# A change to a kernel

A Trainium2 kernel in Tile for eight cores. Each change is traced through the code before it is run; then its result is given, and at the end why.

## The inputs

From the reference program:

~~~python
kernel_name = 'mk_seq_preln_d2_jaxref_r8_2ea513'
~~~

The reference program's inputs, by name, type and shape, before any split over the cores:

~~~text
L0_attn_x: bfloat16 [2, 1024, 128]
L0_attn_Wg: bfloat16 [128, 128]
L0_attn_bg: bfloat16 [128]
L0_attn_Wv: bfloat16 [128, 128]
L0_attn_bv: bfloat16 [128]
L0_attn_Wd: bfloat16 [128, 128]
L0_attn_bd: bfloat16 [128]
L0_ffn_norm_scale: bfloat16 [128]
L0_ffn_w_router: bfloat16 [8, 128]
L0_ffn_w_up: bfloat16 [8, 512, 128]
L0_ffn_w_down: bfloat16 [8, 128, 256]
L1_attn_Wqkv: bfloat16 [1536, 128]
L1_attn_Wo: bfloat16 [128, 512]
L1_ffn_Wr: bfloat16 [128, 8]
L1_ffn_br: bfloat16 [8]
L1_ffn_W1: bfloat16 [8, 128, 512]
L1_ffn_b1: bfloat16 [8, 512]
L1_ffn_W2: bfloat16 [8, 512, 128]
L1_ffn_b2: bfloat16 [8, 128]
~~~

## The kernel

This version passes the check below.

~~~python
import numpy as np
import ml_dtypes
from contextlib import ExitStack
from concourse import mybir
import concourse.bass as bass
F32 = mybir.dt.float32
BF = mybir.dt.bfloat16
U32 = mybir.dt.uint32
ACT = mybir.ActivationFunctionType
ALU = mybir.AluOpType
AX = mybir.AxisListType
ENG = mybir.EngineType
G8 = [list(range(8))]
ALL = ("core_a", "core_b", "hbm")
def input_shard_spec():
    return {
        "L0_attn_x": ("core_a", ("core_b", "hbm"), None),
        "L0_ffn_w_up": (ALL, None, None),
        "L0_ffn_w_down": (ALL, None, None),
        "L1_attn_Wqkv": (ALL, None),
    }
def _const_bf():
    ident = np.eye(128)
    tri = np.triu(np.ones((128, 128)))
    T, D = 1024, 64
    pos = np.arange(T, dtype=np.float32)[:, None]
    div = np.exp(np.arange(0, D, 2, dtype=np.float32) * np.float32(-np.log(10000.0) / D))
    ang = pos * div
    pe = np.stack([np.sin(ang), np.cos(ang)], axis=-1).reshape(T, D)
    peT = np.concatenate([pe.T, pe.T], axis=0)
    a = np.concatenate([ident, 0.5 * ident, tri], axis=1).astype(ml_dtypes.bfloat16)
    return a, peT.astype(ml_dtypes.bfloat16)
def _core_table():
    t = np.zeros((8, 24), np.float32)
    for r in range(8):
        for s in range(8):
            m = 1.0 if (s // 4 == r // 4 and s > r) else 0.0
            t[r, s] = m
            t[r, 8 + s] = 1.0 - m
            t[r, 16 + s] = 1.0 if s // 4 == r // 4 else 0.0
    return t
def kernel(tc, ins, outs):
    with ExitStack() as es:
        es.enter_context(tc.manual_schedule(engines={ENG.PE, ENG.Activation, ENG.DVE}))
        _body(tc, ins, outs, es)
def _body(tc, ins, outs, es):
    nc = tc.nc
    P = es.enter_context(tc.sbuf_pool(name="sb", bufs=1))
    W2 = es.enter_context(tc.sbuf_pool(name="rot", bufs=3))
    cbf, pet = _const_bf()
    cbf_d = nc.inline_tensor(cbf, name="cbf")
    pet_d = nc.inline_tensor(pet, name="pet")
    ct_d = nc.inline_tensor(_core_table(), name="ctab")
    x = P.tile([128, 2, 128], BF, name="x")
    nc.sync.dma_start(out=x[:], in_=ins["L0_attn_x"].rearrange("b (p t) d -> p (b t) d", t=2))
    wup = P.tile([128, 2, 2, 128], BF, name="wup")
    nc.sync.dma_start(out=wup[:], in_=ins["L0_ffn_w_up"].rearrange("o (g p j) d -> p (o g) j d", g=2, p=128))
    cb = P.tile([128, 384], BF, name="cb")
    nc.sync.dma_start(out=cb[:], in_=cbf_d[:, :])
    wg3 = P.tile([128, 3, 128], BF, name="wg3")
    brow = P.tile([1, 4, 128], BF, name="brow")
    for i, k in enumerate(["L0_attn_bd", "L0_attn_bg", "L0_attn_bv"]):
        nc.gpsimd.dma_start(out=brow[:, i, :], in_=ins[k][:].unsqueeze(0))
    for i, k in enumerate(["L0_attn_Wd", "L0_attn_Wg", "L0_attn_Wv"]):
        nc.sync.dma_start(out=wg3[:, i, :], in_=ins[k][:, :])
    wdn = P.tile([128, 256], BF, name="wdn")
    nc.sync.dma_start(out=wdn[:], in_=ins["L0_ffn_w_down"].rearrange("o d f -> (o d) f"))
    pid = nc.gpsimd.partition_id()
    ct = P.tile([128, 24], F32, name="ct")
    nc.gpsimd.dma_start(out=ct[:], in_=ct_d[bass.ds(pid, 1), :].to_broadcast([128, 24]))
    nc.sync.dma_start(out=brow[:, 3, :], in_=ins["L0_ffn_norm_scale"][:].unsqueeze(0))
    wr0 = P.tile([8, 128], BF, name="wr0")
    nc.sync.dma_start(out=wr0[:], in_=ins["L0_ffn_w_router"][:, :])
    wqkv = P.tile([96, 2, 128], BF, name="wqkv")
    nc.sync.dma_start(out=wqkv[:], in_=ins["L1_attn_Wqkv"].rearrange("(p j) d -> p j d", j=2))
    wo = P.tile([128, 512], BF, name="wo")
    nc.sync.dma_start(out=wo[:], in_=ins["L1_attn_Wo"][:, :])
    wr1 = P.tile([128, 8], BF, name="wr1")
    nc.sync.dma_start(out=wr1[:], in_=ins["L1_ffn_Wr"][:, :])
    br1 = P.tile([1, 8], BF, name="br1")
    nc.sync.dma_start(out=br1[:], in_=ins["L1_ffn_br"][:].unsqueeze(0))
    b1r = P.tile([8, 512], BF, name="b1r")
    nc.sync.dma_start(out=b1r[:], in_=ins["L1_ffn_b1"][:, :])
    b2r = P.tile([1, 8, 128], BF, name="b2r")
    nc.sync.dma_start(out=b2r[:], in_=ins["L1_ffn_b2"][:, :].unsqueeze(0))
    pe = P.tile([128, 1024], BF, name="pe")
    w1 = P.tile([128, 8, 512], BF, name="w1")
    w2 = P.tile([128, 8, 4, 128], BF, name="w2")
    ident = cb[:, 0:128]
    hident = cb[:, 128:256]
    tri = cb[:, 256:384]
    eps5 = P.tile([128, 1], F32, name="eps5")
    nc.vector.memset(eps5[:], 1e-5)
    eps11 = P.tile([128, 1], F32, name="eps11")
    nc.vector.memset(eps11[:], 1e-11)
    ones = P.tile([128, 1], BF, name="ones")
    nc.vector.memset(ones[:], 1.0)
    orow = P.tile([1, 128], BF, name="orow")
    nc.vector.memset(orow[:], 1.0)
    hrow = P.tile([1, 1], BF, name="hrow")
    nc.vector.memset(hrow[:], 0.5)
    qrt = P.tile([1, 1], BF, name="qrt")
    nc.vector.memset(qrt[:], 0.25)
    zeros = P.tile([128, 256], BF, name="zeros")
    nc.vector.memset(zeros[:], 0.0)
    wz = P.tile([128, 512], BF, name="wz")
    nc.vector.memset(wz[:], 0.0)
    iot = P.tile([128, 8], F32, name="iot")
    for e in range(8):
        nc.vector.memset(iot[:, e : e + 1], float(e))
    Q = P.tile([128, 1024], BF, name="Q")
    KZ = [P.tile([128, 1024], BF, name="KZ%d" % b) for b in range(2)]
    V = P.tile([128, 16, 65], BF, name="V")
    junk = P.tile([128, 4], F32, name="junk")
    def preload(fn, after):
        nc.scalar.activation(junk[:, 0:1], after, fn, scale=0.0)
    def stats(src, tag):
        st = P.tile([128, 2, 6], F32, name="st" + tag)
        mv = P.tile([128, 2, 2], F32, name="mv" + tag)
        for t in range(2):
            nc.vector.bn_stats(st[:, t, :], src[:, t, :])
        for t in range(2):
            nc.vector.bn_aggr(mv[:, t, :], st[:, t, :])
        return mv
    def root(mv, tag, eps, scale=1.0):
        sd = P.tile([128, 2], F32, name="sd" + tag)
        nc.scalar.activation(sd[:], mv[:, :, 1], ACT.Sqrt, bias=eps[:], scale=scale)
        return sd
    def inv(sd, tag):
        rs = P.tile([128, 2], F32, name="rs" + tag)
        nc.vector.reciprocal(rs[:], sd[:])
        return rs
    def normalize(dst, src, mv, rs, eng=None):
        for t in range(2):
            (eng or nc.vector).tensor_scalar(dst[:, t, :], src[:, t, :], mv[:, t, 0:1], rs[:, t : t + 1], ALU.subtract, ALU.mult)
    def flip2(ps, src):
        for t in range(2):
            nc.tensor.transpose(ps[:, t, :], src[:, t, :], ident)
    with tc.psum_pool(name="psA", bufs=1) as pa:
        pwm = pa.tile([128, 256], F32, name="pwm")
        def warm(n, cols=256, to=None):
            for _ in range(n):
                nc.tensor.matmul((pwm if to is None else to)[:, 0:cols], lhsT=wz[:, 0:128], rhs=wz[:, 0:cols], start=True, stop=True)
        preload(ACT.Sqrt, eps5[:])
        mvA = stats(x, "A")
        sdA = root(mvA, "A", eps5)
        preload(ACT.Silu, sdA[:, 0:1])
        rsA = inv(sdA, "A")
        xa = P.tile([128, 2, 128], BF, name="xa")
        normalize(xa, x, mvA, rsA)
        pw = pa.tile([128, 4, 128], BF, name="pw", tag="pw")
        for g in range(2):
            for j in range(2):
                nc.tensor.transpose(pw[:, g * 2 + j, :], wup[:, g, j, :], ident)
        wmu = P.tile([128, 512], BF, name="wmu")
        nc.scalar.copy(wmu[:], pw[:].rearrange("p a b -> p (a b)"))
        wall = P.tile([128, 8, 512], BF, name="wall")
        with tc.collective(replica_groups=G8, shared_outs=[wall[:]], sems=1) as cc:
            n = cc.remote_dma_broadcast_einops(wall[:], wmu[:], remote_sem=cc.sems[0], repeat="R p f -> S p R f")
            cc.wait_inc(cc.sems[0], n, acquire=[wall[:]])
        ptA = pa.tile([128, 2, 128], BF, name="ptA", tag="pt")
        flip2(ptA, xa)
        xaT = P.tile([128, 256], BF, name="xaT")
        nc.vector.tensor_copy(xaT[:].rearrange("d (p t) -> d t p", t=2), ptA[:])
        pb = pa.tile([128, 4], F32, name="pb", tag="pb")
        for i, r in enumerate((hrow, hrow, orow)):
            nc.tensor.matmul(pb[:, i : i + 1], lhsT=brow[:, i, :], rhs=r[:, 0:1], start=True, stop=True)
        bcol = P.tile([128, 3], F32, name="bcol")
        nc.vector.tensor_copy(bcol[:], pb[:, 0:3])
        gts = []
        pg3 = []
        for i in range(3):
            pg = pa.tile([128, 256], F32, name="pg%d" % i)
            nc.tensor.matmul(pg[:], lhsT=wg3[:, i, :], rhs=xaT[:], start=True, stop=True)
            pg3.append(pg)
        for i, sc in enumerate((0.5, 0.5, 1.0)):
            tg = P.tile([128, 256], F32 if i == 0 else BF, name="tg%d" % i)
            nc.scalar.activation(tg[:], pg3[i][:], ACT.Tanh, bias=bcol[:, i : i + 1], scale=sc)
            gts.append(tg)
        td, tg, tv = gts
        preload(ACT.Sqrt, tv[:, 0:1])
        pwd = pa.tile([128, 2, 128], BF, name="pwd", tag="pt")
        for j in range(2):
            nc.tensor.transpose(pwd[:, j, :], wdn[:].rearrange("d (p j) -> d j p", j=2)[:, j, :], ident)
        wmd = P.tile([128, 256], BF, name="wmd")
        nc.vector.tensor_copy(wmd[:], pwd[:].rearrange("p a b -> p (a b)"))
        a = P.tile([128, 256], F32, name="a")
        nc.vector.tensor_scalar(a[:], td[:], 0.499, 0.5, ALU.mult, ALU.add)
        Pp = P.tile([128, 256], BF, name="Pp")
        nc.vector.tensor_tensor_scan(Pp[:], a[:], zeros[:], 1.0, ALU.mult, ALU.add)
        xs = P.tile([128, 256], BF, name="xs")
        nc.vector.scalar_tensor_tensor(xs[:], tg[:], 1.0, tv[:], ALU.add, ALU.mult)
        ssrc = P.tile([128, 8, 2], F32, name="ssrc")
        nc.vector.scalar_tensor_tensor(ssrc[:, :, 0], ct[:, 0:8], Pp[:, 255:256], ct[:, 8:16], ALU.mult, ALU.add)
        hl = P.tile([128, 256], BF, name="hl")
        nc.vector.tensor_tensor_scan(hl[:], a[:], xs[:], 0.0, ALU.mult, ALU.add)
        nc.vector.tensor_scalar(ssrc[:, :, 1], ct[:, 0:8], hl[:, 255:256], None, ALU.mult)
        srcv = P.tile([128, 8, 2], F32, name="srcv")
        with tc.collective(replica_groups=G8, shared_outs=[srcv[:]], sems=1) as cc:
            n = cc.remote_dma_broadcast_einops(srcv[:], ssrc[:], remote_sem=cc.sems[0], rearrange="R p S c -> S p R c")
            cc.wait_inc(cc.sems[0], n, acquire=[srcv[:]])
        wdall = P.tile([128, 8, 256], BF, name="wdall")
        with tc.collective(replica_groups=G8, shared_outs=[wdall[:]], sems=1) as cc:
            n = cc.remote_dma_broadcast_einops(wdall[:], wmd[:], remote_sem=cc.sems[0], repeat="R p f -> S p R f")
            cc.wait_inc(cc.sems[0], n, acquire=[wdall[:]])
        po = pa.tile([64, 8, 128], BF, name="po", tag="pw")
        for h in range(8):
            nc.tensor.transpose(po[:, h, :], wo[:, h * 64 : h * 64 + 64], ident)
        pq = pa.tile([128, 2, 96], BF, name="pq", tag="pt")
        for j in range(2):
            nc.tensor.transpose(pq[:, j, :], wqkv[:, j, :], ident[0:96, 0:96])
        woT = P.tile([64, 8, 128], BF, name="woT")
        nc.vector.tensor_copy(woT[:], po[:])
        px = pa.tile([128, 2, 128], F32, name="px", tag="pg0")
        hlv = hl[:].rearrange("e (p t) -> e t p", t=2)
        ppv = Pp[:].rearrange("e (p t) -> e t p", t=2)
        for t in range(2):
            nc.tensor.matmul(px[:, t, :], lhsT=hlv[:, t, :], rhs=hident, start=(t == 0), stop=False)
        hin = P.tile([128, 8], F32, name="hin")
        hini = nc.vector.tensor_tensor_scan(hin[:], srcv[:, :, 0], srcv[:, :, 1], 0.0, ALU.mult, ALU.add)
        for wdst, wsrc in (
            (pe[:], pet_d[:, :]),
            (w1[:], ins["L1_ffn_W1"].rearrange("e d f -> d e f")),
            (w2[:], ins["L1_ffn_W2"].rearrange("e (p j) d -> p e j d", j=4)),
        ):
            dma = nc.sync.dma_start(out=wdst, in_=wsrc)
            tc.add_manual_dep(dma.ins, hini.ins.name, mybir.DependencyInfo(mybir.DependencyClass.Sync, mybir.DependencyReason.DATA), reason="bulk load after the scan exchange")
        dg = P.tile([128, 128], BF, name="dg")
        nc.vector.tensor_scalar(dg[:], hident, hin[:, 7:8], None, ALU.mult)
        for t in range(2):
            nc.tensor.matmul(px[:, t, :], lhsT=ppv[:, t, :], rhs=dg[:], start=False, stop=(t == 1))
        x1 = P.tile([128, 2, 128], F32, name="x1")
        nc.vector.tensor_tensor(x1[:], px[:], x[:], ALU.add)
        pm = pa.tile([128, 48], BF, name="pm", tag="pb")
        nc.tensor.transpose(pm[:, 0:8], wr0[:], ident[0:8, 0:8])
        for j in range(4):
            nc.tensor.transpose(pm[:, 8 + 8 * j : 16 + 8 * j], b1r[:].rearrange("e (p j) -> e j p", j=4)[:, j, :], ident[0:8, 0:8])
        pns = pa.tile([128, 1], F32, name="pns", tag="pg1")
        nc.tensor.matmul(pns[:], lhsT=brow[:, 3, :], rhs=orow[:, 0:1], start=True, stop=True)
        warm(12)
        mvB = stats(x1, "B")
        sdX = root(mvB, "X", eps11, scale=1.0 + 1e-6)
        sdB = root(mvB, "B", eps5)
        preload(ACT.Silu, sdB[:, 0:1])
        wqkT = P.tile([128, 192], BF, name="wqkT")
        nc.vector.tensor_copy(wqkT[:].rearrange("d (p j) -> d j p", j=2), pq[:])
        rsX = inv(sdX, "X")
        xn = P.tile([128, 2, 128], BF, name="xn")
        normalize(xn, x1, mvB, rsX)
        ptB = pa.tile([128, 2, 128], BF, name="ptB", tag="pt")
        flip2(ptB, xn)
        rsB = inv(sdB, "B")
        nscol = P.tile([128, 1], F32, name="nscol")
        nc.vector.tensor_copy(nscol[:], pns[:])
        wrT = P.tile([128, 8], BF, name="wrT")
        nc.vector.tensor_copy(wrT[:], pm[:, 0:8])
        xnT = P.tile([128, 2, 128], BF, name="xnT")
        nc.vector.tensor_scalar(xnT[:], ptB[:], nscol[:], None, ALU.mult)
        psr = pa.tile([128, 2, 8], F32, name="psr", tag="pg1")
        for t in range(2):
            nc.tensor.matmul(psr[:, t, :], lhsT=xnT[:, t, :], rhs=wrT[:], start=True, stop=True)
        mx = P.tile([128, 2, 8], F32, name="mx")
        ix = P.tile([128, 2, 8], U32, name="ix")
        rsc = P.tile([128, 2, 8], F32, name="rsc")
        nc.vector.tensor_copy(rsc[:], psr[:])
        for t in range(2):
            nc.vector.max(mx[:, t, :], rsc[:, t, :])
        dl = P.tile([128, 2], F32, name="dl")
        nc.vector.tensor_tensor(dl[:], mx[:, :, 0], mx[:, :, 1], ALU.subtract)
        for t in range(2):
            nc.vector.max_index(ix[:, t, :], mx[:, t, :], rsc[:, t, :])
        b1T = P.tile([128, 4, 8], F32, name="b1T")
        nc.vector.tensor_copy(b1T[:].rearrange("p j e -> p (j e)"), pm[:, 8:40])
        wr1f = P.tile([128, 8], F32, name="wr1f")
        nc.vector.tensor_scalar(wr1f[:], wr1[:], 1.0 / 1024.0, None, ALU.mult)
        tdl = P.tile([128, 2], F32, name="tdl")
        ixf = P.tile([128, 2, 8], F32, name="ixf")
        wt = P.tile([128, 2, 2], F32, name="wt")
        oh = P.tile([128, 2, 2, 8], F32, name="oh")
        we = P.tile([128, 2, 8], F32, name="we")
        nc.vector.tensor_copy(ixf[:], ix[:])
        for k in range(2):
            nc.vector.tensor_tensor(oh[:, k], iot[:].unsqueeze(1).to_broadcast([128, 2, 8]), ixf[:, :, k : k + 1].to_broadcast([128, 2, 8]), ALU.is_equal)
        def router_tail():
            nc.scalar.activation(tdl[:], dl[:], ACT.Tanh, scale=0.5)
            nc.gpsimd.tensor_scalar(wt[:, 0, :], tdl[:], 0.5, 0.5, ALU.mult, ALU.add)
            nc.gpsimd.tensor_scalar(wt[:, 1, :], tdl[:], -0.5, 0.5, ALU.mult, ALU.add)
            for k in range(2):
                nc.gpsimd.tensor_tensor(oh[:, k], oh[:, k], wt[:, k, :].unsqueeze(2).to_broadcast([128, 2, 8]), ALU.mult)
            nc.gpsimd.tensor_tensor(we[:], oh[:, 0], oh[:, 1], ALU.add)
    base = P.tile([128, 2, 128], F32, name="base")
    with tc.psum_pool(name="psB", bufs=1, reuse_waits="tile") as pb_:
        pacc = pb_.tile([128, 2, 128], F32, name="pacc")
        xnTf = xnT[:].rearrange("d t p -> d (t p)")
        def up(e):
            pg = pb_.tile([128, 2, 256], F32, name="pgt", tag="pgt", bufs=3)
            pu = pb_.tile([128, 2, 256], F32, name="pu", tag="pu", bufs=2)
            for j in range(2):
                nc.tensor.matmul(pg[:, j, :], lhsT=wall[:, e, (2 + j) * 128 : (3 + j) * 128], rhs=xnTf, start=True, stop=True)
            for j in range(2):
                nc.tensor.matmul(pu[:, j, :], lhsT=wall[:, e, j * 128 : (j + 1) * 128], rhs=xnTf, start=True, stop=True)
            sg = W2.tile([128, 2, 256], BF, name="sg", bufs=4)
            nc.scalar.activation(sg[:], pg[:], ACT.Silu)
            return pu, sg
        def glu(pu, sg):
            h = W2.tile([128, 2, 256], BF, name="h", bufs=4)
            nc.vector.tensor_tensor(h[:], pu[:], sg[:], ALU.mult)
            return h
        def down(e, h):
            py = pb_.tile([128, 2, 128], F32, name="py", tag="py", bufs=2)
            for t in range(2):
                for j in range(2):
                    nc.tensor.matmul(py[:, t, :], lhsT=h[:, j, t * 128 : (t + 1) * 128], rhs=wdall[:, e, j * 128 : (j + 1) * 128], start=(j == 0), stop=(j == 1))
            return py
        def scale(e, py):
            y = W2.tile([128, 2, 128], BF, name="y", bufs=4)
            for t in range(2):
                if t == 1 and e in (1, 2, 4, 5, 7):
                    nc.vector.tensor_scalar(y[:, t, :], py[:, t, :], we[:, t, e : e + 1], None, ALU.mult)
                else:
                    nc.scalar.activation(y[:, t, :], py[:, t, :], ACT.Copy, scale=we[:, t, e : e + 1])
            return y
        def acc(e, y):
            nc.tensor.matmul(pacc[:].rearrange("p t d -> p (t d)"), lhsT=ident, rhs=y[:].rearrange("p t d -> p (t d)"), start=(e == 0), stop=(e == 7))
        us, hs, pys, ys = {}, {}, {}, {}
        for s in range(11):
            if s < 8:
                us[s] = up(s)
            if s == 0:
                router_tail()
                normalize(base, x1, mvB, rsB, eng=nc.gpsimd)
                nc.gpsimd.tensor_tensor(base[:], base[:], x1[:], ALU.add)
            if 1 <= s < 9:
                hs[s - 1] = glu(*us[s - 1])
                pys[s - 1] = down(s - 1, hs[s - 1])
            if 2 <= s < 10:
                ys[s - 2] = scale(s - 2, pys[s - 2])
            if s >= 3:
                acc(s - 3, ys[s - 3])
        x2 = P.tile([128, 2, 128], F32, name="x2")
        nc.vector.tensor_tensor(x2[:], pacc[:], base[:], ALU.add)
    preload(ACT.Sqrt, ys[7][:, 0, 0:1])
    nc.gpsimd.memset(KZ[0][64:128, :], 0.0)
    nc.gpsimd.memset(KZ[1][0:64, :], 0.0)
    nc.gpsimd.memset(V[:, :, 64:65], 1.0)
    xall = P.tile([128, 8, 256], BF, name="xall")
    xcT = P.tile([128, 256], BF, name="xcT")
    mvC = stats(x2, "C")
    sdC = root(mvC, "C", eps5)
    preload(ACT.Exp, sdC[:, 0:1])
    rsC = inv(sdC, "C")
    xc = P.tile([128, 2, 128], BF, name="xc")
    normalize(xc, x2, mvC, rsC)
    attT = P.tile([64, 2, 1024], BF, name="attT")
    arx = P.tile([64, 8, 256], BF, name="arx")
    with tc.psum_pool(name="psC", bufs=2, reuse_waits="tile") as pc:
        pwc = pc.tile([128, 512], F32, name="pwc", tag="po")
        ptC = pc.tile([128, 2, 128], BF, name="ptC", tag="pt2")
        warm(10, to=pwc)
        flip2(ptC, xc)
        nc.vector.tensor_copy(xcT[:].rearrange("d (p t) -> d t p", t=2), ptC[:])
        with tc.collective(replica_groups=G8, shared_outs=[xall[:]], sems=1) as cc:
            n = cc.remote_dma_broadcast_einops(xall[:], xcT[:], remote_sem=cc.sems[0], repeat="R p f -> S p R f")
            cc.wait_inc(cc.sems[0], n, acquire=[xall[:]])
        warm(12, to=pwc)
        xf = xall[:].rearrange("d r c -> d (r c)")
        def proj(pk, w0, c):
            nc.tensor.matmul(pk, lhsT=ident, rhs=pe[:, c * 512 : c * 512 + 512], start=True, stop=False)
            for b in range(2):
                nc.tensor.matmul(pk[b * 64 : b * 64 + 64, :], lhsT=wqkT[:, w0 : w0 + 64], rhs=xf[:, b * 1024 + c * 512 : b * 1024 + c * 512 + 512], start=False, stop=True)
        def vproj(b):
            pv = pc.tile([128, 8, 64], F32, name="pv", tag="po")
            for i in range(8):
                nc.tensor.matmul(pv[:, i, :], lhsT=xf[:, b * 1024 + i * 128 : b * 1024 + (i + 1) * 128], rhs=wqkT[:, 128:192], start=True, stop=True)
            nc.vector.tensor_copy(V[:, b * 8 : b * 8 + 8, 0:64], pv[:])
        kk = pc.tile([128, 1024], F32, name="kk", tag="ps")
        qq = pc.tile([128, 1024], F32, name="qq", tag="ps")
        q0 = pc.tile([128, 512], F32, name="q0", tag="pt2")
        proj(kk[:, 0:512], 64, 0)
        proj(qq[:, 0:512], 0, 1)
        proj(kk[:, 512:1024], 64, 1)
        proj(q0[:], 0, 0)
        nc.scalar.copy(KZ[0][0:64, 0:512], kk[0:64, 0:512])
        nc.vector.tensor_copy(Q[:, 512:1024], qq[:, 0:512])
        nc.scalar.copy(KZ[0][0:64, 512:1024], kk[0:64, 512:1024])
        nc.vector.tensor_copy(KZ[1][64:128, 0:512], kk[64:128, 0:512])
        nc.vector.tensor_copy(KZ[1][64:128, 512:1024], kk[64:128, 512:1024])
        vproj(0)
        vproj(1)
        units = [(qt, b) for qt in range(7, -1, -1) for b in range(2)]
        sps = {}
        pts = {}
        pos = {}
        def scores(u):
            qt, b = units[u]
            ps = pc.tile([128, 1024], F32, name="ps", tag="ps")
            for kt in range(qt + 1):
                nc.tensor.matmul(ps[:, kt * 128 : kt * 128 + 128], lhsT=KZ[b][:, kt * 128 : kt * 128 + 128], rhs=Q[:, qt * 128 : qt * 128 + 128], start=True, stop=True)
            sps[u] = ps
        def expo(u):
            qt, b = units[u]
            ps = sps.pop(u)
            W = (qt + 1) * 128
            pt_ = W2.tile([128, 1024], BF, name="PT", bufs=4)
            nc.scalar.activation(pt_[:, 0:W], ps[:, 0:W], ACT.Exp, scale=0.125)
            nc.vector.tensor_tensor(pt_[:, W - 128 : W], pt_[:, W - 128 : W], tri, ALU.mult)
            pts[u] = pt_
        def attend(u):
            qt, b = units[u]
            pt_ = pts.pop(u)
            if b == 0:
                pos[qt] = pc.tile([128, 2, 65], F32, name="po", tag="po")
            o = pos[qt]
            for kt in range(qt + 1):
                nc.tensor.matmul(o[:, b, :], lhsT=pt_[:, kt * 128 : kt * 128 + 128], rhs=V[:, b * 8 + kt, :], start=(kt == 0), stop=(kt == qt))
        def fin(qt):
            o = pos.pop(qt)
            rden = W2.tile([128, 2], F32, name="rden")
            nc.vector.reciprocal(rden[:], o[:, :, 64])
            att = W2.tile([128, 2, 64], BF, name="att")
            nc.vector.tensor_tensor(att[:], o[:, :, 0:64], rden[:].unsqueeze(2).to_broadcast([128, 2, 64]), ALU.mult)
            return att
        def flip(qt, att):
            pt2 = pc.tile([64, 2, 128], BF, name="pt2", tag="pt2")
            for b in range(2):
                nc.tensor.transpose(pt2[:, b, :], att[:, b, :], ident)
            nc.vector.tensor_copy(attT[:, :, qt * 128 : qt * 128 + 128], pt2[:])
        scores(0)
        scores(1)
        atts = {}
        for u in range(16):
            expo(u)
            if u == 0:
                nc.vector.tensor_copy(Q[:, 0:512], q0[:])
            if u + 2 < 16:
                scores(u + 2)
            if u >= 1:
                attend(u - 1)
            if u >= 2 and u % 2 == 0:
                atts[units[u - 1][0]] = fin(units[u - 1][0])
            if u >= 3 and u % 2 == 1:
                flip(units[u - 2][0], atts[units[u - 2][0]])
        attend(15)
        preload(ACT.Sqrt, rsC[:, 0:1])
        flip(0, fin(0))
        with tc.collective(replica_groups=G8, shared_outs=[arx[:]], sems=1) as cc:
            n = cc.remote_dma_broadcast_einops(arx[:], attT[:].rearrange("f b (s c) -> f (b s) c", s=4), remote_sem=cc.sems[0], rearrange="R f S c -> S f R c")
            cc.wait_inc(cc.sems[0], n, acquire=[arx[:]])
    with tc.psum_pool(name="psD", bufs=1, reuse_waits="tile") as pd:
        pwd_ = pd.tile([128, 256], F32, name="pwd_")
        pp_ = pd.tile([128, 2, 128], F32, name="pp_")
        warm(9, to=pwd_)
        arv = arx[:].rearrange("f r (p t) -> f r t p", t=2)
        for t in range(2):
            for h in range(8):
                nc.tensor.matmul(pp_[:, t, :], lhsT=arv[:, h, t, :], rhs=woT[:, h, :], start=(h == 0), stop=(h == 7))
        warm(10, to=pwd_)
        x3 = P.tile([128, 2, 128], F32, name="x3")
        nc.vector.tensor_tensor(x3[:], pp_[:], x2[:], ALU.add)
        mvD = stats(x3, "D")
        sdD = root(mvD, "D", eps5)
        rsD = inv(sdD, "D")
        xh = P.tile([128, 2, 128], BF, name="xh")
        normalize(xh, x3, mvD, rsD)
        pxs = pd.tile([128, 1], F32, name="pxs")
        for t in range(2):
            nc.tensor.matmul(pxs[:], lhsT=xh[:, t, :], rhs=ones[:], start=(t == 0), stop=(t == 1))
        xsum = P.tile([128, 1], F32, name="xsum")
        nc.vector.tensor_copy(xsum[:], pxs[:])
        psc = pd.tile([1, 8], F32, name="psc")
        nc.tensor.matmul(psc[:], lhsT=qrt[:], rhs=br1[:], start=True, stop=False)
        ptD = pd.tile([128, 2, 128], BF, name="ptD")
        flip2(ptD, xh)
        nc.tensor.matmul(psc[:], lhsT=xsum[:], rhs=wr1f[:], start=False, stop=True)
        scs = P.tile([1, 8, 8], F32, name="scs")
        nc.vector.tensor_tensor(scs[:], psc[:].unsqueeze(1).to_broadcast([1, 8, 8]), ct[0:1, 16:24].unsqueeze(2).to_broadcast([1, 8, 8]), ALU.mult)
        scr = P.tile([1, 8, 8], F32, name="scr")
        with tc.collective(replica_groups=G8, shared_outs=[scr[:]], sems=1) as cc:
            n = cc.remote_dma_broadcast_einops(scr[:], scs[:], remote_sem=cc.sems[0], rearrange="R p S e -> S p R e")
            cc.wait_inc(cc.sems[0], n, acquire=[scr[:]])
        warm(10, to=pwd_)
        xhT = P.tile([128, 2, 128], BF, name="xhT")
        nc.vector.tensor_copy(xhT[:], ptD[:])
        sc = P.tile([1, 8], F32, name="sc")
        nc.vector.reduce_sum(sc[:], scr[:].rearrange("p r e -> p e r"), axis=AX.X)
        mx1 = P.tile([1, 8], F32, name="mx1")
        ix1 = P.tile([1, 8], U32, name="ix1")
        nc.vector.max(mx1[:], sc[:])
        nc.vector.max_index(ix1[:], mx1[:], sc[:])
        rp = nc.tensor.value_load(ix1[0:1, 0:1], min_val=0, max_val=7)
        ra = nc.scalar.value_load(ix1[0:1, 0:1], min_val=0, max_val=7)
        rv = nc.vector.value_load(ix1[0:1, 0:1], min_val=0, max_val=7)
        hT = P.tile([128, 4, 256], BF, name="hT")
        xhf = xhT[:].rearrange("d t p -> d (t p)")
        pf = pd.tile([128, 2, 128], F32, name="pf")
        for j in range(4):
            ph = pd.tile([128, 256], F32, name="ph", tag="ph", bufs=2)
            nc.tensor.matmul(ph[:], lhsT=w1[:, bass.ds(rp, 1), :].rearrange("d o (p j) -> d (o j) p", j=4)[:, j, :], rhs=xhf, start=True, stop=True)
            if j % 2 == 0:
                nc.scalar.activation(hT[:, j, :], ph[:], ACT.Relu, bias=b1T[:, j, bass.ds(ra, 1)])
            else:
                nc.vector.tensor_scalar(hT[:, j, :], ph[:], b1T[:, j, bass.ds(rv, 1)], 0.0, ALU.add, ALU.max)
        for t in range(2):
            nc.tensor.matmul(pf[:, t, :], lhsT=orow[:], rhs=b2r[:, bass.ds(rp, 1), :].rearrange("p o d -> p (o d)"), start=(t == 0), stop=False)
        for j in range(4):
            for t in range(2):
                nc.tensor.matmul(pf[:, t, :], lhsT=hT[:, j, t * 128 : (t + 1) * 128], rhs=w2[:, bass.ds(rp, 1), j, :].rearrange("p o d -> p (o d)"), start=False, stop=(j == 3 and t == 1))
        ob = P.tile([128, 256], BF, name="ob")
        nc.vector.tensor_tensor(ob[:].rearrange("p (t d) -> p t d", t=2), pf[:], x3[:], ALU.add)
        oall = P.tile([128, 8, 256], BF, name="oall")
        with tc.collective(replica_groups=G8, shared_outs=[oall[:]], sems=1) as cc:
            n = cc.remote_dma_broadcast_einops(oall[:], ob[:], remote_sem=cc.sems[0], repeat="R p f -> S p R f")
            cc.wait_inc(cc.sems[0], n, acquire=[oall[:]])
        nc.sync.dma_start(
            out=outs[0].rearrange("b (r p t) d -> p (b r) t d", p=128, t=2),
            in_=oall[:].rearrange("p r (t d) -> p r t d", t=2),
        )
~~~

## The check

Each version is built for the chip and then run in the instruction-level simulator with its race detector on. The run must end, and the outputs must be finite and agree with the reference within bounds. A version can fail by a data race, a semaphore race, a deadlock, NaN or inf, wrong values, a read of memory that it has not written, or a refusal by the build. The simulator fills memory that was never written with NaN and refuses most reads of bytes that still belong to an earlier tile. Tile gives a tile its slot at its first write; tiles of one tag take their slots in the order in which the code first writes them, while other ready work may be reordered; a deadlock over slots is found when the kernel is built.

## Change 1, to the kernel above

~~~diff
--- before.py
+++ after.py
@@ -29,7 +29,8 @@
     pe = np.stack([np.sin(ang), np.cos(ang)], axis=-1).reshape(T, D)
     peT = np.concatenate([pe.T, pe.T], axis=0)
     a = np.concatenate([ident, 0.5 * ident, tri], axis=1).astype(ml_dtypes.bfloat16)
-    return a, peT.astype(ml_dtypes.bfloat16)
+    sel = np.repeat(np.eye(8), 128, axis=1).astype(ml_dtypes.bfloat16)
+    return a, sel, peT.astype(ml_dtypes.bfloat16)
 def _core_table():
     t = np.zeros((8, 24), np.float32)
     for r in range(8):
@@ -47,8 +48,9 @@
     nc = tc.nc
     P = es.enter_context(tc.sbuf_pool(name="sb", bufs=1))
     W2 = es.enter_context(tc.sbuf_pool(name="rot", bufs=3))
-    cbf, pet = _const_bf()
+    cbf, sel_c, pet = _const_bf()
     cbf_d = nc.inline_tensor(cbf, name="cbf")
+    sel_d = nc.inline_tensor(sel_c, name="selc")
     pet_d = nc.inline_tensor(pet, name="pet")
     ct_d = nc.inline_tensor(_core_table(), name="ctab")
     x = P.tile([128, 2, 128], BF, name="x")
@@ -83,6 +85,8 @@
     nc.sync.dma_start(out=b1r[:], in_=ins["L1_ffn_b1"][:, :])
     b2r = P.tile([1, 8, 128], BF, name="b2r")
     nc.sync.dma_start(out=b2r[:], in_=ins["L1_ffn_b2"][:, :].unsqueeze(0))
+    sel = P.tile([8, 8, 128], BF, name="sel")
+    nc.sync.dma_start(out=sel[:].rearrange("k e d -> k (e d)"), in_=sel_d[:, :])
     pe = P.tile([128, 1024], BF, name="pe")
     w1 = P.tile([128, 8, 512], BF, name="w1")
     w2 = P.tile([128, 8, 4, 128], BF, name="w2")
@@ -109,7 +113,7 @@
     for e in range(8):
         nc.vector.memset(iot[:, e : e + 1], float(e))
     Q = P.tile([128, 1024], BF, name="Q")
-    KZ = [P.tile([128, 1024], BF, name="KZ%d" % b) for b in range(2)]
+    K = P.tile([128, 1024], BF, name="K")
     V = P.tile([128, 16, 65], BF, name="V")
     junk = P.tile([128, 4], F32, name="junk")
     def preload(fn, after):
@@ -155,9 +159,11 @@
         wmu = P.tile([128, 512], BF, name="wmu")
         nc.scalar.copy(wmu[:], pw[:].rearrange("p a b -> p (a b)"))
         wall = P.tile([128, 8, 512], BF, name="wall")
-        with tc.collective(replica_groups=G8, shared_outs=[wall[:]], sems=1) as cc:
-            n = cc.remote_dma_broadcast_einops(wall[:], wmu[:], remote_sem=cc.sems[0], repeat="R p f -> S p R f")
-            cc.wait_inc(cc.sems[0], n, acquire=[wall[:]])
+        wdall = P.tile([128, 8, 256], BF, name="wdall")
+        srcv = P.tile([128, 8, 2], F32, name="srcv")
+        cca = tc.collective(replica_groups=G8, shared_outs=[wall[:], srcv[:], wdall[:]], sems=3)
+        cc = cca.__enter__()
+        nw = cc.remote_dma_broadcast_einops(wall[:], wmu[:], remote_sem=cc.sems[0], repeat="R p f -> S p R f")
         ptA = pa.tile([128, 2, 128], BF, name="ptA", tag="pt")
         flip2(ptA, xa)
         xaT = P.tile([128, 256], BF, name="xaT")
@@ -179,11 +185,6 @@
             gts.append(tg)
         td, tg, tv = gts
         preload(ACT.Sqrt, tv[:, 0:1])
-        pwd = pa.tile([128, 2, 128], BF, name="pwd", tag="pt")
-        for j in range(2):
-            nc.tensor.transpose(pwd[:, j, :], wdn[:].rearrange("d (p j) -> d j p", j=2)[:, j, :], ident)
-        wmd = P.tile([128, 256], BF, name="wmd")
-        nc.vector.tensor_copy(wmd[:], pwd[:].rearrange("p a b -> p (a b)"))
         a = P.tile([128, 256], F32, name="a")
         nc.vector.tensor_scalar(a[:], td[:], 0.499, 0.5, ALU.mult, ALU.add)
         Pp = P.tile([128, 256], BF, name="Pp")
@@ -195,14 +196,17 @@
         hl = P.tile([128, 256], BF, name="hl")
         nc.vector.tensor_tensor_scan(hl[:], a[:], xs[:], 0.0, ALU.mult, ALU.add)
         nc.vector.tensor_scalar(ssrc[:, :, 1], ct[:, 0:8], hl[:, 255:256], None, ALU.mult)
-        srcv = P.tile([128, 8, 2], F32, name="srcv")
-        with tc.collective(replica_groups=G8, shared_outs=[srcv[:]], sems=1) as cc:
-            n = cc.remote_dma_broadcast_einops(srcv[:], ssrc[:], remote_sem=cc.sems[0], rearrange="R p S c -> S p R c")
-            cc.wait_inc(cc.sems[0], n, acquire=[srcv[:]])
-        wdall = P.tile([128, 8, 256], BF, name="wdall")
-        with tc.collective(replica_groups=G8, shared_outs=[wdall[:]], sems=1) as cc:
-            n = cc.remote_dma_broadcast_einops(wdall[:], wmd[:], remote_sem=cc.sems[0], repeat="R p f -> S p R f")
-            cc.wait_inc(cc.sems[0], n, acquire=[wdall[:]])
+        ns = cc.remote_dma_broadcast_einops(srcv[:], ssrc[:], remote_sem=cc.sems[1], rearrange="R p S c -> S p R c")
+        pwd = pa.tile([128, 2, 128], BF, name="pwd", tag="pt")
+        for j in range(2):
+            nc.tensor.transpose(pwd[:, j, :], wdn[:].rearrange("d (p j) -> d j p", j=2)[:, j, :], ident)
+        wmd = P.tile([128, 256], BF, name="wmd")
+        nc.scalar.copy(wmd[:], pwd[:].rearrange("p a b -> p (a b)"))
+        nd = cc.remote_dma_broadcast_einops(wdall[:], wmd[:], remote_sem=cc.sems[2], repeat="R p f -> S p R f")
+        cc.wait_inc(cc.sems[1], ns, acquire=[srcv[:]])
+        cc.wait_inc(cc.sems[0], nw, acquire=[wall[:]])
+        cc.wait_inc(cc.sems[2], nd, acquire=[wdall[:]])
+        cca.__exit__(None, None, None)
         po = pa.tile([64, 8, 128], BF, name="po", tag="pw")
         for h in range(8):
             nc.tensor.transpose(po[:, h, :], wo[:, h * 64 : h * 64 + 64], ident)
@@ -269,79 +273,94 @@
         nc.vector.tensor_tensor(dl[:], mx[:, :, 0], mx[:, :, 1], ALU.subtract)
         for t in range(2):
             nc.vector.max_index(ix[:, t, :], mx[:, t, :], rsc[:, t, :])
-        b1T = P.tile([128, 4, 8], F32, name="b1T")
-        nc.vector.tensor_copy(b1T[:].rearrange("p j e -> p (j e)"), pm[:, 8:40])
-        wr1f = P.tile([128, 8], F32, name="wr1f")
-        nc.vector.tensor_scalar(wr1f[:], wr1[:], 1.0 / 1024.0, None, ALU.mult)
         tdl = P.tile([128, 2], F32, name="tdl")
         ixf = P.tile([128, 2, 8], F32, name="ixf")
-        wt = P.tile([128, 2, 2], F32, name="wt")
-        oh = P.tile([128, 2, 2, 8], F32, name="oh")
-        we = P.tile([128, 2, 8], F32, name="we")
+        oh = P.tile([128, 2, 2, 8], BF, name="oh")
+        osum = P.tile([128, 2, 8], BF, name="osum")
+        odif = P.tile([128, 2, 8], BF, name="odif")
+        we = P.tile([128, 2, 8], BF, name="we")
         nc.vector.tensor_copy(ixf[:], ix[:])
-        for k in range(2):
-            nc.vector.tensor_tensor(oh[:, k], iot[:].unsqueeze(1).to_broadcast([128, 2, 8]), ixf[:, :, k : k + 1].to_broadcast([128, 2, 8]), ALU.is_equal)
-        def router_tail():
-            nc.scalar.activation(tdl[:], dl[:], ACT.Tanh, scale=0.5)
-            nc.gpsimd.tensor_scalar(wt[:, 0, :], tdl[:], 0.5, 0.5, ALU.mult, ALU.add)
-            nc.gpsimd.tensor_scalar(wt[:, 1, :], tdl[:], -0.5, 0.5, ALU.mult, ALU.add)
+        for t in range(2):
             for k in range(2):
-                nc.gpsimd.tensor_tensor(oh[:, k], oh[:, k], wt[:, k, :].unsqueeze(2).to_broadcast([128, 2, 8]), ALU.mult)
-            nc.gpsimd.tensor_tensor(we[:], oh[:, 0], oh[:, 1], ALU.add)
+                nc.vector.tensor_scalar(oh[:, k, t, :], iot[:], ixf[:, t, k : k + 1], 0.5, ALU.is_equal, ALU.mult)
+        nc.vector.tensor_tensor(osum[:], oh[:, 0], oh[:, 1], ALU.add)
+        nc.vector.tensor_tensor(odif[:], oh[:, 0], oh[:, 1], ALU.subtract)
     base = P.tile([128, 2, 128], F32, name="base")
+    xe = P.tile([128, 8, 256], BF, name="xe")
+    wbs = P.tile([128, 8, 256], BF, name="wbs")
+    b1T = P.tile([128, 4, 8], F32, name="b1T")
+    wr1f = P.tile([128, 8], F32, name="wr1f")
     with tc.psum_pool(name="psB", bufs=1, reuse_waits="tile") as pb_:
         pacc = pb_.tile([128, 2, 128], F32, name="pacc")
         xnTf = xnT[:].rearrange("d t p -> d (t p)")
-        def up(e):
-            pg = pb_.tile([128, 2, 256], F32, name="pgt", tag="pgt", bufs=3)
-            pu = pb_.tile([128, 2, 256], F32, name="pu", tag="pu", bufs=2)
+        normalize(base, x1, mvB, rsB, eng=nc.gpsimd)
+        nc.gpsimd.tensor_tensor(base[:], base[:], x1[:], ALU.add)
+        def gate(e):
+            pg = pb_.tile([128, 2, 256], F32, name="pgt", tag="pgt", bufs=2)
             for j in range(2):
                 nc.tensor.matmul(pg[:, j, :], lhsT=wall[:, e, (2 + j) * 128 : (3 + j) * 128], rhs=xnTf, start=True, stop=True)
+            sg = W2.tile([128, 2, 256], BF, name="sg", bufs=6)
+            nc.scalar.activation(sg[:], pg[:], ACT.Silu)
+            return sg
+        def wbc(q):
+            pw2 = pb_.tile([128, 2, 256], F32, name="pwb", tag="pwb", bufs=2)
+            for i in range(2):
+                nc.tensor.matmul(pw2[:, i, :], lhsT=sel[:, 2 * q + i, :], rhs=weT[:], start=True, stop=True)
+            return pw2
+        def up(e):
+            pu = pb_.tile([128, 2, 256], F32, name="pu", tag="pu", bufs=3)
             for j in range(2):
-                nc.tensor.matmul(pu[:, j, :], lhsT=wall[:, e, j * 128 : (j + 1) * 128], rhs=xnTf, start=True, stop=True)
-            sg = W2.tile([128, 2, 256], BF, name="sg", bufs=4)
-            nc.scalar.activation(sg[:], pg[:], ACT.Silu)
-            return pu, sg
+                nc.tensor.matmul(pu[:, j, :], lhsT=wall[:, e, j * 128 : (j + 1) * 128], rhs=xe[:, e, :], start=True, stop=True)
+            return pu
         def glu(pu, sg):
             h = W2.tile([128, 2, 256], BF, name="h", bufs=4)
             nc.vector.tensor_tensor(h[:], pu[:], sg[:], ALU.mult)
             return h
         def down(e, h):
-            py = pb_.tile([128, 2, 128], F32, name="py", tag="py", bufs=2)
             for t in range(2):
                 for j in range(2):
-                    nc.tensor.matmul(py[:, t, :], lhsT=h[:, j, t * 128 : (t + 1) * 128], rhs=wdall[:, e, j * 128 : (j + 1) * 128], start=(j == 0), stop=(j == 1))
-            return py
-        def scale(e, py):
-            y = W2.tile([128, 2, 128], BF, name="y", bufs=4)
-            for t in range(2):
-                if t == 1 and e in (1, 2, 4, 5, 7):
-                    nc.vector.tensor_scalar(y[:, t, :], py[:, t, :], we[:, t, e : e + 1], None, ALU.mult)
-                else:
-                    nc.scalar.activation(y[:, t, :], py[:, t, :], ACT.Copy, scale=we[:, t, e : e + 1])
-            return y
-        def acc(e, y):
-            nc.tensor.matmul(pacc[:].rearrange("p t d -> p (t d)"), lhsT=ident, rhs=y[:].rearrange("p t d -> p (t d)"), start=(e == 0), stop=(e == 7))
-        us, hs, pys, ys = {}, {}, {}, {}
-        for s in range(11):
-            if s < 8:
-                us[s] = up(s)
-            if s == 0:
-                router_tail()
-                normalize(base, x1, mvB, rsB, eng=nc.gpsimd)
-                nc.gpsimd.tensor_tensor(base[:], base[:], x1[:], ALU.add)
-            if 1 <= s < 9:
-                hs[s - 1] = glu(*us[s - 1])
-                pys[s - 1] = down(s - 1, hs[s - 1])
-            if 2 <= s < 10:
-                ys[s - 2] = scale(s - 2, pys[s - 2])
-            if s >= 3:
-                acc(s - 3, ys[s - 3])
+                    nc.tensor.matmul(pacc[:, t, :], lhsT=h[:, j, t * 128 : (t + 1) * 128], rhs=wdall[:, e, j * 128 : (j + 1) * 128], start=(e == 0 and t == 0 and j == 0), stop=(e == 7 and t == 1 and j == 1))
+        sgs, us, hs = {}, {}, {}
+        sgs[0] = gate(0)
+        nc.scalar.activation(tdl[:], dl[:], ACT.Tanh, scale=0.5)
+        sgs[1] = gate(1)
+        for t in range(2):
+            nc.vector.scalar_tensor_tensor(we[:, t, :], odif[:, t, :], tdl[:, t : t + 1], osum[:, t, :], ALU.mult, ALU.add)
+        sgs[2] = gate(2)
+        pwt = pb_.tile([8, 2, 128], BF, name="pwt", tag="pu", bufs=3)
+        flip2(pwt, we)
+        weT = P.tile([8, 256], BF, name="weT")
+        nc.vector.tensor_copy(weT[:], pwt[:].rearrange("e t p -> e (t p)"))
+        nc.vector.tensor_copy(b1T[:].rearrange("p j e -> p (j e)"), pm[:, 8:40])
+        wb0 = wbc(0)
+        sgs[3] = gate(3)
+        wb1 = wbc(1)
+        for e in range(2):
+            nc.vector.tensor_tensor(xe[:, e, :], wb0[:, e, :], xnTf, ALU.mult)
+        nc.scalar.copy(wbs[:, 2:4, :], wb1[:])
+        for e in range(2, 4):
+            nc.gpsimd.tensor_tensor(xe[:, e, :], wbs[:, e, :], xnTf, ALU.mult)
+        us[0] = up(0)
+        us[1] = up(1)
+        wbt = {}
+        for e in range(8):
+            hs[e] = glu(us[e], sgs[e])
+            if e + 4 < 8:
+                sgs[e + 4] = gate(e + 4)
+            if e in (0, 2):
+                q = 2 + e // 2
+                wbt[q] = wbc(q)
+                nc.scalar.copy(wbs[:, 2 * q : 2 * q + 2, :], wbt[q][:])
+                for k in range(2 * q, 2 * q + 2):
+                    nc.gpsimd.tensor_tensor(xe[:, k, :], wbs[:, k, :], xnTf, ALU.mult)
+            if e == 1:
+                nc.vector.tensor_scalar(wr1f[:], wr1[:], 1.0 / 1024.0, None, ALU.mult)
+            if e + 2 < 8:
+                us[e + 2] = up(e + 2)
+            down(e, hs[e])
         x2 = P.tile([128, 2, 128], F32, name="x2")
         nc.vector.tensor_tensor(x2[:], pacc[:], base[:], ALU.add)
-    preload(ACT.Sqrt, ys[7][:, 0, 0:1])
-    nc.gpsimd.memset(KZ[0][64:128, :], 0.0)
-    nc.gpsimd.memset(KZ[1][0:64, :], 0.0)
+    preload(ACT.Sqrt, sgs[7][:, 0, 0:1])
     nc.gpsimd.memset(V[:, :, 64:65], 1.0)
     xall = P.tile([128, 8, 256], BF, name="xall")
     xcT = P.tile([128, 256], BF, name="xcT")
@@ -362,57 +381,62 @@
         with tc.collective(replica_groups=G8, shared_outs=[xall[:]], sems=1) as cc:
             n = cc.remote_dma_broadcast_einops(xall[:], xcT[:], remote_sem=cc.sems[0], repeat="R p f -> S p R f")
             cc.wait_inc(cc.sems[0], n, acquire=[xall[:]])
-        warm(12, to=pwc)
         xf = xall[:].rearrange("d r c -> d (r c)")
-        def proj(pk, w0, c):
-            nc.tensor.matmul(pk, lhsT=ident, rhs=pe[:, c * 512 : c * 512 + 512], start=True, stop=False)
-            for b in range(2):
-                nc.tensor.matmul(pk[b * 64 : b * 64 + 64, :], lhsT=wqkT[:, w0 : w0 + 64], rhs=xf[:, b * 1024 + c * 512 : b * 1024 + c * 512 + 512], start=False, stop=True)
-        def vproj(b):
+        kk = pc.tile([128, 1024], F32, name="kk", tag="ps")
+        qq = pc.tile([128, 1024], F32, name="qq", tag="ps")
+        for c in range(2):
+            for dst in (kk, qq):
+                nc.tensor.matmul(dst[:, c * 512 : c * 512 + 512], lhsT=ident, rhs=pe[:, c * 512 : c * 512 + 512], start=True, stop=False)
+        warm(8, to=pwc)
+        for c in range(2):
+            for dst, w0 in ((kk, 64), (qq, 0)):
+                for b in range(2):
+                    nc.tensor.matmul(dst[b * 64 : b * 64 + 64, c * 512 : c * 512 + 512], lhsT=wqkT[:, w0 : w0 + 64], rhs=xf[:, b * 1024 + c * 512 : b * 1024 + c * 512 + 512], start=False, stop=True)
+        nc.scalar.copy(K[:, 0:512], kk[:, 0:512])
+        nc.vector.tensor_copy(Q[:, 0:512], qq[:, 0:512])
+        nc.vector.tensor_copy(K[:, 512:1024], kk[:, 512:1024])
+        nc.vector.tensor_copy(Q[:, 512:1024], qq[:, 512:1024])
+        for b in range(2):
             pv = pc.tile([128, 8, 64], F32, name="pv", tag="po")
             for i in range(8):
                 nc.tensor.matmul(pv[:, i, :], lhsT=xf[:, b * 1024 + i * 128 : b * 1024 + (i + 1) * 128], rhs=wqkT[:, 128:192], start=True, stop=True)
             nc.vector.tensor_copy(V[:, b * 8 : b * 8 + 8, 0:64], pv[:])
-        kk = pc.tile([128, 1024], F32, name="kk", tag="ps")
-        qq = pc.tile([128, 1024], F32, name="qq", tag="ps")
-        q0 = pc.tile([128, 512], F32, name="q0", tag="pt2")
-        proj(kk[:, 0:512], 64, 0)
-        proj(qq[:, 0:512], 0, 1)
-        proj(kk[:, 512:1024], 64, 1)
-        proj(q0[:], 0, 0)
-        nc.scalar.copy(KZ[0][0:64, 0:512], kk[0:64, 0:512])
-        nc.vector.tensor_copy(Q[:, 512:1024], qq[:, 0:512])
-        nc.scalar.copy(KZ[0][0:64, 512:1024], kk[0:64, 512:1024])
-        nc.vector.tensor_copy(KZ[1][64:128, 0:512], kk[64:128, 0:512])
-        nc.vector.tensor_copy(KZ[1][64:128, 512:1024], kk[64:128, 512:1024])
-        vproj(0)
-        vproj(1)
-        units = [(qt, b) for qt in range(7, -1, -1) for b in range(2)]
+        units = []
+        for qt in (3, 7, 1, 6, 0, 5, 2, 4):
+            units.append((qt, 0, min(qt + 1, 4)))
+            if qt >= 4:
+                units.append((qt, 4, qt + 1))
+        NU = len(units)
         sps = {}
         pts = {}
         pos = {}
+        atts = {}
         def scores(u):
-            qt, b = units[u]
-            ps = pc.tile([128, 1024], F32, name="ps", tag="ps")
-            for kt in range(qt + 1):
-                nc.tensor.matmul(ps[:, kt * 128 : kt * 128 + 128], lhsT=KZ[b][:, kt * 128 : kt * 128 + 128], rhs=Q[:, qt * 128 : qt * 128 + 128], start=True, stop=True)
+            qt, k0, k1 = units[u]
+            ps = pc.tile([128, 2, 512], F32, name="ps", tag="ps")
+            for kt in range(k0, k1):
+                for b in range(2):
+                    nc.tensor.matmul(ps[:, b, (kt - k0) * 128 : (kt - k0) * 128 + 128], lhsT=K[b * 64 : b * 64 + 64, kt * 128 : kt * 128 + 128], rhs=Q[b * 64 : b * 64 + 64, qt * 128 : qt * 128 + 128], start=True, stop=True)
             sps[u] = ps
         def expo(u):
-            qt, b = units[u]
+            qt, k0, k1 = units[u]
             ps = sps.pop(u)
-            W = (qt + 1) * 128
-            pt_ = W2.tile([128, 1024], BF, name="PT", bufs=4)
-            nc.scalar.activation(pt_[:, 0:W], ps[:, 0:W], ACT.Exp, scale=0.125)
-            nc.vector.tensor_tensor(pt_[:, W - 128 : W], pt_[:, W - 128 : W], tri, ALU.mult)
+            w = (k1 - k0) * 128
+            pt_ = W2.tile([128, 2, 512], BF, name="PT", bufs=4)
+            nc.scalar.activation(pt_[:, :, 0:w], ps[:, :, 0:w], ACT.Exp, scale=0.125)
+            if k1 == qt + 1:
+                eng = nc.vector if u >= NU - 2 else nc.gpsimd
+                eng.tensor_tensor(pt_[:, :, w - 128 : w], pt_[:, :, w - 128 : w], tri.unsqueeze(1).to_broadcast([128, 2, 128]), ALU.mult)
             pts[u] = pt_
         def attend(u):
-            qt, b = units[u]
+            qt, k0, k1 = units[u]
             pt_ = pts.pop(u)
-            if b == 0:
+            if k0 == 0:
                 pos[qt] = pc.tile([128, 2, 65], F32, name="po", tag="po")
             o = pos[qt]
-            for kt in range(qt + 1):
-                nc.tensor.matmul(o[:, b, :], lhsT=pt_[:, kt * 128 : kt * 128 + 128], rhs=V[:, b * 8 + kt, :], start=(kt == 0), stop=(kt == qt))
+            for kt in range(k0, k1):
+                for b in range(2):
+                    nc.tensor.matmul(o[:, b, :], lhsT=pt_[:, b, (kt - k0) * 128 : (kt - k0) * 128 + 128], rhs=V[:, b * 8 + kt, :], start=(kt == 0 and b == 0), stop=(kt == qt and b == 1))
         def fin(qt):
             o = pos.pop(qt)
             rden = W2.tile([128, 2], F32, name="rden")
@@ -427,28 +451,32 @@
             nc.vector.tensor_copy(attT[:, :, qt * 128 : qt * 128 + 128], pt2[:])
         scores(0)
         scores(1)
-        atts = {}
-        for u in range(16):
+        ready = []
+        for u in range(NU):
             expo(u)
-            if u == 0:
-                nc.vector.tensor_copy(Q[:, 0:512], q0[:])
-            if u + 2 < 16:
+            if u + 2 < NU:
                 scores(u + 2)
+            if ready:
+                qt = ready.pop()
+                flip(qt, atts.pop(qt))
             if u >= 1:
                 attend(u - 1)
-            if u >= 2 and u % 2 == 0:
-                atts[units[u - 1][0]] = fin(units[u - 1][0])
-            if u >= 3 and u % 2 == 1:
-                flip(units[u - 2][0], atts[units[u - 2][0]])
-        attend(15)
+                qt, k0, k1 = units[u - 1]
+                if k1 == qt + 1:
+                    atts[qt] = fin(qt)
+                    ready.append(qt)
+        attend(NU - 1)
         preload(ACT.Sqrt, rsC[:, 0:1])
-        flip(0, fin(0))
+        for qt in ready:
+            flip(qt, atts[qt])
+        qt = units[NU - 1][0]
+        flip(qt, fin(qt))
         with tc.collective(replica_groups=G8, shared_outs=[arx[:]], sems=1) as cc:
             n = cc.remote_dma_broadcast_einops(arx[:], attT[:].rearrange("f b (s c) -> f (b s) c", s=4), remote_sem=cc.sems[0], rearrange="R f S c -> S f R c")
             cc.wait_inc(cc.sems[0], n, acquire=[arx[:]])
     with tc.psum_pool(name="psD", bufs=1, reuse_waits="tile") as pd:
         pwd_ = pd.tile([128, 256], F32, name="pwd_")
-        pp_ = pd.tile([128, 2, 128], F32, name="pp_")
+        pp_ = pd.tile([128, 2, 128], F32, name="pp_", tag="pp")
         warm(9, to=pwd_)
         arv = arx[:].rearrange("f r (p t) -> f r t p", t=2)
         for t in range(2):
@@ -462,12 +490,12 @@
         rsD = inv(sdD, "D")
         xh = P.tile([128, 2, 128], BF, name="xh")
         normalize(xh, x3, mvD, rsD)
-        pxs = pd.tile([128, 1], F32, name="pxs")
+        pxs = pd.tile([128, 1], F32, name="pxs", tag="sm")
         for t in range(2):
             nc.tensor.matmul(pxs[:], lhsT=xh[:, t, :], rhs=ones[:], start=(t == 0), stop=(t == 1))
         xsum = P.tile([128, 1], F32, name="xsum")
         nc.vector.tensor_copy(xsum[:], pxs[:])
-        psc = pd.tile([1, 8], F32, name="psc")
+        psc = pd.tile([1, 8], F32, name="psc", tag="sm")
         nc.tensor.matmul(psc[:], lhsT=qrt[:], rhs=br1[:], start=True, stop=False)
         ptD = pd.tile([128, 2, 128], BF, name="ptD")
         flip2(ptD, xh)
@@ -492,9 +520,9 @@
         rv = nc.vector.value_load(ix1[0:1, 0:1], min_val=0, max_val=7)
         hT = P.tile([128, 4, 256], BF, name="hT")
         xhf = xhT[:].rearrange("d t p -> d (t p)")
-        pf = pd.tile([128, 2, 128], F32, name="pf")
+        pf = pd.tile([128, 2, 128], F32, name="pf", tag="pp")
         for j in range(4):
-            ph = pd.tile([128, 256], F32, name="ph", tag="ph", bufs=2)
+            ph = pd.tile([128, 256], F32, name="ph", tag="ph", bufs=4)
             nc.tensor.matmul(ph[:], lhsT=w1[:, bass.ds(rp, 1), :].rearrange("d o (p j) -> d (o j) p", j=4)[:, j, :], rhs=xhf, start=True, stop=True)
             if j % 2 == 0:
                 nc.scalar.activation(hT[:, j, :], ph[:], ACT.Relu, bias=b1T[:, j, bass.ds(ra, 1)])
@@ -508,10 +536,12 @@
         ob = P.tile([128, 256], BF, name="ob")
         nc.vector.tensor_tensor(ob[:].rearrange("p (t d) -> p t d", t=2), pf[:], x3[:], ALU.add)
         oall = P.tile([128, 8, 256], BF, name="oall")
-        with tc.collective(replica_groups=G8, shared_outs=[oall[:]], sems=1) as cc:
-            n = cc.remote_dma_broadcast_einops(oall[:], ob[:], remote_sem=cc.sems[0], repeat="R p f -> S p R f")
-            cc.wait_inc(cc.sems[0], n, acquire=[oall[:]])
-        nc.sync.dma_start(
-            out=outs[0].rearrange("b (r p t) d -> p (b r) t d", p=128, t=2),
-            in_=oall[:].rearrange("p r (t d) -> p r t d", t=2),
-        )
+        half = [slice(0, 64), slice(64, 128)]
+        ov = outs[0].rearrange("b (r p t) d -> p (b r) t d", p=128, t=2)
+        with tc.collective(replica_groups=G8, shared_outs=[oall[:]], sems=2) as cc:
+            for i, hs_ in enumerate(half):
+                n = cc.remote_dma_broadcast_einops(oall[hs_], ob[hs_], remote_sem=cc.sems[i], repeat="R p f -> S p R f")
+            for i, hs_ in enumerate(half):
+                cc.wait_inc(cc.sems[i], n, acquire=[oall[hs_]])
+        for hs_ in half:
+            nc.sync.dma_start(out=ov[hs_], in_=oall[hs_].rearrange("p r (t d) -> p r t d", t=2))
~~~

### Trace

1. The hunks in order.
- Constants: `_const_bf` also returns `sel` (8 x 1024), loaded into an SBUF tile [8, 8, 128].
- `KZ` pair becomes one `K` [128, 1024].
- Exchanges: three collectives become one with `sems=3`, opened by `cca.__enter__()` and covering `wall`, `srcv`, `wdall`. `pwd`/`wmd` move later and the copy moves to ScalarE.
- Router: one-hots scaled by 0.5, `osum`/`odif`; `b1T` and `wr1f` leave the psA block.
- psB: tags pacc 1, pgt 2, pwb 2, pu 3; new `xe`, `wbs`, `weT`; `py` and `y` go.
- psC: `kk`/`qq` projections, 12 score units, `ps` [128, 2, 512].
- psD: tags pp and sm shared, `ph` bufs 4.
- Output: broadcast in two halves, `sems=2`.

2. Selector. `np.repeat(np.eye(8), 128, axis=1)` gives row k equal to 1 in columns 128k to 128k+127. So `sel[:, e, :]` as lhsT [8, 128] against `weT` [8, 256] gives weight e of every token on all 128 partitions. `weT` is ordered `(t p)`, as is `xnTf`. The broadcast weights fit.

3. Router values. `oh` is 0.5 at the chosen expert. `odif*tdl + osum` gives 0.5+0.5·tanh for the first and 0.5−0.5·tanh for the second, the former `wt` values. Weighting the up input instead of the down output is equivalent, because `up` is linear in `xe`. Only bf16 rounding differs.

4. Combined collective. Each transfer has its own semaphore: `sems[0]` with `nw`, `sems[1]` with `ns`, `sems[2]` with `nd`. Each wait names its own buffer in `acquire`. First readers (`hin`, `gate(0)`, `down(0)`) follow all three waits. No two transfers share a count. What entering the collective emits is not printed.

5. `pwd` on tag pt: the order is now ptA, pwd, pq, ptB. `pwd` waits for the `xaT` copy and `pq` for the `wmd` copy; both precede the waiting writes. No cycle here.

6. psB accumulation. `pacc` takes 1 KiB of one bank. Only (e=0, t=0, j=0) has `start`. The Trainium skill's PSUM page states that `first_mm` clears bits over the whole 2 KiB bank and that a later matmul overwrites where the bit is clear. The t=1 half therefore starts by overwrite and then adds. Correct.

7. psB rotation.
- pu: pwt slot 0, up0 slot 1, up1 slot 2, up2 slot 0 after `weT`, up3 slot 1 after glu(0), which precedes it.
- pgt: gate2 waits on Silu 0, gate3 on Silu 1.
- pwb: wbc(2) waits on the two DVE `xe` products, wbc(3) on the ScalarE copy of wb1.
- sg: six slots, and sg6 waits on glu(0).
- Middle trip e=2: glu2, gate6, wbc(3), up4 (reads xe4, made on GpSimd at e=0), down2.
- Last trip e=7: glu7, down7.
These waits all point backward. GpSimd reads `wbs` in SBUF, never PSUM.

8. The moved `b1T` copy. Formerly it stood inside `with tc.psum_pool(name="psA", ...)`. Now `nc.vector.tensor_copy(b1T..., pm[:, 8:40])` stands in psB, after psA has closed. `pm` is a psA tile with tag pb. Does psB leave that bank alone? psB needs 1+2+2+3 = 8 banks, all of PSUM, so one psB slot must lie on `pm`'s bank.

9. Which one? Counting banks in call order: psA has pwm 0, pw 1, pt 2, pb 3, pg0 to pg2 4 to 6. psB calls pacc (0), pgt (1, 2), then `pwt` on tag pu (3, 4, 5), then pwb (6, 7). On that count `pwt` falls on bank 3, which is `pm`'s. The placement rule itself is not printed, so this is likely, not certain.

10. Consequence. If `pm`'s release depends on all its accessors, the `pwt` transposes wait for the `b1T` copy. DVE order is `we`, `weT` copy (reads `pwt`), then `b1T` copy. `manual_schedule` names DVE and PE, so that order is the written one. So `pwt` waits for `b1T`, `b1T` stands behind `weT`, and `weT` waits for `pwt`: a cycle. A pgt slot on that bank would cycle likewise. If `pm` instead lay under pacc, pwb or a later pu slot, their first writes come after the copy and the wait is met. If the pool's close ended `pm` regardless, the read would meet another tile's bytes.

11. psC banks. kk, qq and `ps` take 2 banks each in 2 slots, po 2, pt2 2: total 8. `scores` uses row tiles 0 to 63 and 64 to 127, writing `ps[:, 0]` and `ps[:, 1]`, which are separate banks. The two row tiles never write one bank.

12. psC loop. Units: (3,0,4), (7,0,4), (7,4,8), (1,0,2), (6,0,4), (6,4,7), (0,0,1), (5,0,4), (5,4,6), (2,0,3), (4,0,4), (4,4,5). At u=1, fin(3); at u=2, flip(3); at u=11, flip(2); after the loop, attend(11) and flip(4). All eight query tiles reach `attT`. In `attend` only kt=0, b=0 has `start`; b=1 overwrites on clear bits. `expo` reads only the w columns written. The GpSimd mask works on SBUF.

13. psD: 1+1+1+1+4 = 8 banks. `psc` waits for `xsum`, and `pf` for `x3`; both are earlier. The output halves use `sems[0]` and `sems[1]`, and the equal shapes share `n`. SBUF growth is about 10 KiB, which is small.

14. Weighing. All else closes; the deciding place is the read of `pm` after its pool has closed, with psB covering every bank. On the counted layout the wait cycle of step 10 would be found at build. A pass would need the overlapping slot to be one first written after the copy. The forecast is a deadlock, with a stale-tile read as the alternative and real weight left for a pass.

Verdict before the run: it deadlocks (chance of passing: 42 in 100).

### Result

The version deadlocked.

~~~text
concourse.bass_interp.DeadlockException: Deadlock detected!
Core 0, ins I-352, BassTilePoolBoundary (release boundary of pool psA) from kernel.py::143 deadlocked waiting for instruction I-388, InstTensorCopy from kernel.py::334 to complete in instruction I-352
Core 0, ins I-352, BassTilePoolBoundary (release boundary of pool psA) from kernel.py::143 deadlocked waiting for instruction I-1090, BassTileRelease from test.py::544 to start in instruction I-352
Core 0, ins I-358, BassTilePoolBoundary (alloc boundary of pool psB) from kernel.py::293 deadlocked waiting for instruction I-352, BassTilePoolBoundary (release boundary of pool psA) from kernel.py::143 to start in instruction I-358
Core 0, ins I-366, InstMatmult from kernel.py::301 deadlocked waiting for instruction I-358, BassTilePoolBoundary (alloc boundary of pool psB) from kernel.py::293 to complete in instruction I-366
Core 0, ins I-367, InstMatmult from kernel.py::301 deadlocked waiting for instruction I-358, BassTilePoolBoundary (alloc boundary of pool psB) from kernel.py::293 to complete in instruction I-367
Core 0, ins I-367, InstMatmult from kernel.py::301 deadlocked waiting for instruction I-366, InstMatmult from kernel.py::301 to start in instruction I-367
Core 0, ins I-369, InstActivation from kernel.py::303 deadlocked waiting for instruction I-366, InstMatmult from kernel.py::301 to complete in instruction I-369
Core 0, ins I-369, InstActivation from kernel.py::303 deadlocked waiting for instruction I-367, InstMatmult from kernel.py::301 to complete in instruction I-369
Core 0, ins I-369, InstActivation from kernel.py::303 deadlocked waiting for instruction I-358, BassTilePoolBoundary (alloc boundary of pool p
~~~

## Trying a fix

Steps 8 and 10 found the read and a cycle. Counted from line 301, line 334 (I-388) is the `b1T` copy from `pm`. `psA`'s release boundary I-352 waits for it, `psB`'s I-358 for I-352, and gate matmuls I-366 and I-367 for I-358. The message is cut.

~~~diff
--- before.py
+++ after.py
@@ -274,4 +274,6 @@
         for t in range(2):
             nc.vector.max_index(ix[:, t, :], mx[:, t, :], rsc[:, t, :])
+        b1T = P.tile([128, 4, 8], F32, name="b1T")
+        nc.vector.tensor_copy(b1T[:].rearrange("p j e -> p (j e)"), pm[:, 8:40])
         tdl = P.tile([128, 2], F32, name="tdl")
         ixf = P.tile([128, 2, 8], F32, name="ixf")
@@ -289,5 +291,4 @@
     xe = P.tile([128, 8, 256], BF, name="xe")
     wbs = P.tile([128, 8, 256], BF, name="wbs")
-    b1T = P.tile([128, 4, 8], F32, name="b1T")
     wr1f = P.tile([128, 8], F32, name="wr1f")
     with tc.psum_pool(name="psB", bufs=1, reuse_waits="tile") as pb_:
@@ -332,5 +333,4 @@
         weT = P.tile([8, 256], BF, name="weT")
         nc.vector.tensor_copy(weT[:], pwt[:].rearrange("e t p -> e (t p)"))
-        nc.vector.tensor_copy(b1T[:].rearrange("p j e -> p (j e)"), pm[:, 8:40])
         wb0 = wbc(0)
         sgs[3] = gate(3)
~~~

The copy returns to the `psA` block, after the transposes that fill `pm`, so the release of `psA` no longer waits for work behind the opening of `psB`. No other `psA` tile is read later. Bank and SBUF totals stay the same. The remaining risk is a second fault hidden behind the deadlock: the combined collective, the row-tiled scores or the half broadcasts, none of which has been shown to run to its end. Chance of passing: 80 in 100.

The patched version passed the check.

The run confirms the cure: the patch cures the fault and the check ends with correct outputs; the patched version was not run on a chip. The combined collective, the row-tiled scores and the half broadcasts named as risks also passed. Given up is only the late place of the `b1T` copy: on DVE it now stands ahead of the router's `ixf` copy. After `odif`, still inside `psA`, would serve too.

## Why change 1 failed

The deciding rule comes from the message: the opening of `psB` waits for the whole of `psA` to be released, whichever bank `pm` holds, although `psB` has `reuse_waits="tile"`. The late copy stands on DVE behind the `weT` copy, which needs `psB`; that DVE link rests on the code. Before the change the copy stood inside the `psA` block, where nothing ahead of it on DVE needed `psB`.

On a chip. The build stops while the instructions are being ordered, so no program exists and nothing reaches a chip.

The trace in hindsight. The deadlock and the late `pm` read were right, but the mechanism was only partly so: steps 8 to 10 worked by bank. Step 10 decided it.

Step 10 is false in "If `pm` instead lay under pacc, pwb or a later pu slot, their first writes come after the copy and the wait is met": the pool boundary holds back already `gate(0)`, whatever the bank. Step 14's "A pass would need the overlapping slot to be one first written after the copy" fails likewise. Step 9 rested on a guessed placement, and its count is not needed.

The message names no bank, so the placement stays open but does not matter. The stale-tile doubt is settled: the release of psA waits for the copy.

Step 13's "about 10 KiB" recounts to roughly 8.5 KiB. The patched version passed, so no second fault was hidden, and step 14's "All else closes" holds for the check.

To carry over. When a change moves a use of a PSUM tile past the close of its pool, check whether that use must come after work that needs the next pool, through the fixed order of its engine or through its operands; here the next pool's opening waited for the whole earlier pool, not for one bank.
